# A change to a kernel

A Trainium2 kernel in raw Bass. Each change is traced through the code before it is run; then its result is given, and at the end why.

## The inputs

From the reference program:

~~~python
kernel_name = 'mk_gps_d1_gnn_r8_39b3cf'
~~~

The reference program's inputs, by name, type and shape:

~~~text
x: float32 [1250, 512]
src: int32 [20000]
dst: int32 [20000]
L0_gnn_W1: float32 [512, 512]
L0_gnn_b1: float32 [512]
L0_gnn_gamma: float32 [512]
L0_gnn_beta: float32 [512]
L0_gnn_W2: float32 [512, 512]
L0_gnn_b2: float32 [512]
L0_mix_Wq: float32 [512, 512]
L0_mix_bq: float32 [512]
L0_mix_Wk: float32 [512, 512]
L0_mix_bk: float32 [512]
L0_mix_Wv: float32 [512, 512]
L0_mix_bv: float32 [512]
L0_mix_Wo: float32 [512, 512]
L0_mix_bo: float32 [512]
L0_ffn_router_w: float32 [64, 512]
L0_ffn_w1: float32 [256, 512]
L0_ffn_b1: float32 [256]
L0_ffn_w2: float32 [512, 256]
L0_ffn_b2: float32 [512]
~~~

## The kernel

This version passes the check below. Parts that the changes do not touch are left out, as marked.

~~~python
from contextlib import ExitStack
import concourse.bass as bass
from concourse import mybir
F32 = mybir.dt.float32
F32R = mybir.dt.float32r
BF16 = mybir.dt.bfloat16
FP16 = mybir.dt.float16
I32 = mybir.dt.int32
U32 = mybir.dt.uint32
ALU = mybir.AluOpType
ACT = mybir.ActivationFunctionType
AX_X = mybir.AxisListType.X
P = 128
KIB = 1024
class Chain:
    def __init__(self, eng, sem):
        self.eng, self.sem, self.n = eng, sem, 0
    def __call__(self, ins):
        self.n = self.n + 1
        ins.then_inc(self.sem, 1)
        self.eng.wait_ge(self.sem, self.n)
def gps_layer(nc, x, src, dst, W1, b1, gamma, beta, W2, b2, WqT, bq, WkT, bk, WvT, bv, WoT, bo,
              rwT, w1T, fb1, w2T, fb2, out):
    T, D = x.shape
    NB = -(-T // P)
    TP = NB * P
    LAST = T - (NB - 1) * P
    KC = D // P
    H = 8
    DH = D // H
    NPAIR = H // 2
    TILES = [(c, min(512, TP - c)) for c in range(0, TP, 512)]
    KTILES = [(c, min(512, T - c)) for c in range(0, T, 512)]
    CW = T + 1
    CTILES = [(c, min(512, CW - c)) for c in range(0, CW, 512)]
    NT = len(TILES)
    E = src.shape[0]
    EP = max(p for p in range(1, P + 1) if E % p == 0)
    EC = E // EP
    SC = 4 * P
    NSC = -(-E // SC) + NB
    NSC += NSC % 2
    NCH = 4 * NSC
    NE = rwT.shape[1]
    F = w1T.shape[1]
    FC = F // P
    CAP = 512
    NG = H * NB
    EPS_K, EPS_LN = 1e-6, 1e-5
    q_dram = nc.dram_tensor("q_scratch", [2, D, TP], F32, kind="Internal").ap()
    k_dram = nc.dram_tensor("k_scratch", [2, D, TP], F32, kind="Internal").ap()
    v_dram = nc.dram_tensor("v_scratch", [P, H, NB * P], F32, kind="Internal").ap()
    e_dram = nc.dram_tensor("edge_scratch", [P * NCH, 2], I32, kind="Internal").ap()
    with ExitStack() as ctx:
        def sb(name, shape, dt):
            return ctx.enter_context(nc.sbuf_tensor(name, shape, dt))
        def sem(name):
            return ctx.enter_context(nc.semaphore(name))
        ident = sb("ident", [P, P], F32)
        ones_m = sb("ones_m", [P, P], F32)
        mask_a = sb("mask_a", [P, P], F32)
        mask_b = sb("mask_b", [P, P], F32)
        head_ones = sb("head_ones", [P, P], F32)
        before = sb("before", [P, P], F32)
        iota_f = sb("iota_f", [P, P], F32)
        iota_h = sb("iota_h", [P, TP], FP16)
        ln_mv = sb("ln_mv", [P, NB, 2], F32)
        ln_st = sb("ln_st", [P, NB, 6], F32)
        rstd = sb("rstd", [P, NB], F32)
        nt_a = sb("nt_a", [P, NB], F32)
        nt_i = sb("nt_i", [P, NB], I32)
        rowsum = sb("rowsum", [P, NG], F32)
# ... lines 73 to 75 left out
        deg = sb("deg", [P, NB], F32)
# ... lines 77 to 89 left out
        def at(name, kib, shape, dt):
            return nc.alloc_sbuf_tensor_at(name, shape, dt, offset=arena_base + int(kib * KIB))
        H1 = at("H1", 177, [P, NB, D], F32)
        VV = at("VV", 0, [P, H, NB, P], F32R)
        XT = [at("xt_hi", 40, [P, KC, TP], F32R), at("xt_lo", 60, [P, KC, TP], F32R)]
        WH = [[at(f"w{r}_{'hl'[k]}", 80 + 16 * r + 8 * k, [P, KC, D], F32R) for k in range(2)] for r in range(2)]
        WRAW = [at(f"wraw{r}", 112 + 8 * r, [P, KC, D], F32) for r in range(2)]
        X = at("X", 128, [P, NB, D], F32)
        QF = [at(f"qf{r}", 128 + 15 * r, [P, TP], F32) for r in range(2)]
        QH = [at(f"qh{r}", 133 + 15 * r, [P, TP], F32R) for r in range(2)]
        QL = [at(f"ql{r}", 138 + 15 * r, [P, TP], F32R) for r in range(2)]
# ... lines 101 to 120 left out
        QS = [at(f"qs{r}", 0 + 20 * r, [P, 2, TP], F32R) for r in range(2)]
        KS = [at(f"ks{r}", 10 + 20 * r, [P, TP], F32R) for r in range(2)]
        VS = [at(f"vs{r}", 15 + 20 * r, [P, NB, P], F32R) for r in range(2)]
        PT = [[at(f"pt{r}{'hl'[k]}", 40 + 20 * r + 10 * k, [P, NB, 2 * P], F32R) for k in range(2)] for r in range(2)]
        SN = [at(f"sn{r}", 80 + 5 * r, [P, T], F32) for r in range(2)]
        PR = [at(f"pr{r}", 90 + 5 * r, [P, TP], F32) for r in range(2)]
        OP = at("OP", 100, [P, NPAIR, TP], F32)
        OM = at("OM", 120, [P, NPAIR, TP], F32)
        ON = [at("on_hi", 40, [P, NPAIR, TP], F32R), at("on_lo", 60, [P, NPAIR, TP], F32R)]
        WO = [at("wo_hi", 0, [P, KC, D], F32R), at("wo_lo", 8, [P, KC, D], F32R)]
        WO_RAW = at("wo_raw", 140, [P, KC, D], F32)
# ... lines 132 to 134 left out
        ACC = at("ACC", 157, [P, NB, D], F32)
        CT = at("CT", 105, [P, NB, TP], F32)
        CTR = at("CTR", 105, [P, NB, TP], F32R)
        OHS = [at(f"ohs{r}", 80 + 2.5 * r, [P, TP], BF16) for r in range(8)]
        OHD = [at(f"ohd{r}", 28 + 0.25 * r, [P, P], BF16) for r in range(8)]
        e_load = at("e_load", 24, [P, NCH, 2], I32)
        e_df = at("e_df", 26, [P, NCH], F32)
        oh_dist = [at(f"oh_dist{r}", 16 + 2.5 * r, [P, TP], BF16) for r in range(2)]
        e_sf = at("e_sf", 27, [P, NCH], F32)
        HS = [at("hs_hi", 60, [P, NB, D], F32R), at("hs_lo", 80, [P, NB, D], F32R)]
        G = at("G", 16, [P, KC, TP], F32)
        roots_t = at("roots_t", 100, [1, TP], F32)
        dinv_all = at("dinv_all", 36, [P, TP], F32)
        GR = [at("gr_hi", 177, [P, KC, TP], F32R), at("gr_lo", 16, [P, KC, TP], F32R)]
# ... lines 149 to 153 left out
        XN = [at(f"xn{r}", kib, [P, D], F32) for r, kib in enumerate((36, 38, 3, 5))]
        X2T = [at("x2t_hi", 177, [P, KC, TP], F32R), at("x2t_lo", 40, [P, KC, TP], F32R)]
        RW_RAW = at("rw_raw", 0, [P, KC, NE], F32)
        RW = [at("rw_hi", 1, [P, KC, NE], F32R), at("rw_lo", 2, [P, KC, NE], F32R)]
# ... lines 158 to 162 left out
        LG = at("LG", 100, [P, NB, NE], F32)
        EL = at("EL", 102.5, [P, NB, NE], F32)
        MK = at("MK", 29, [P, NB, NE], F32)
        MR = at("MR", 31.5, [P, NB, NE], F32)
# ... lines 167 to 170 left out
        HF = at("HF", 105, [P, FC, TP], F32)
        HFH = [at("hf_hi", 115, [P, FC, TP], F32R), at("hf_lo", 125, [P, FC, TP], F32R)]
        PS = ctx.enter_context(nc.psum_tensor("PS", [P, 8, 512], F32))
# ... lines 174 to 234 left out
        xr_in = sem("xr_in")
        xr_b = sem("xr_b")
        wo_ps = sem("wo_ps")
        acc_done = sem("acc_done")
        e_ready = sem("e_ready")
        oh_dve = sem("oh_dve")
        oh_dist_done = sem("oh_dist_done")
        oh_act = sem("oh_act")
        ct_ps = sem("ct_ps")
        ct_add = sem("ct_add")
        ct_ready = [sem("ct_ready_even"), sem("ct_ready_odd")]
        dd_ready = sem("dd_ready")
        dr_ps = sem("dr_ps")
        dr_done = sem("dr_done")
        hs_hi = sem("hs_hi")
        hs_lo = sem("hs_lo")
        g_ps = sem("g_ps")
# ... lines 252 to 285 left out
        def blk(b):
            return slice(b * P, (b + 1) * P)
        PARTS = [(0, 4), (4, NB)]
        def pt_banks(b0, b1):
            return ps_flat[:, 3 * 512 + b0 * P:3 * 512 + b1 * P].rearrange("p (b t) -> p b t", b=b1 - b0)
        def row_bcast(v):
            return v.rearrange("(a n) -> a n", a=1).to_broadcast([P, v.shape[0]])
        def w_view(w):
            return w.rearrange("(c p) n -> p c n", p=P)
        @block.sync
        def _(sp):
# ... lines 297 to 316 left out
            def load_head(h, slot):
                rows = bass.ds(h * DH, DH)
                for half in range(2):
                    part = slice(half * DH, (half + 1) * DH)
                    sp.dma_start(QS[slot][part, :, :].bitcast(F32),
                                 q_dram[:, rows, :].rearrange("l d t -> d l t")).then_inc(stack_in[slot], 16)
                    sp.dma_start(KS[slot][part, :].bitcast(F32), k_dram[half, rows, :]).then_inc(stack_in[slot], 16)
                sp.dma_start(VS[slot][:, :, :].bitcast(F32).rearrange("p b d -> p (b d)"),
                             v_dram[:, bass.ds(h, 1), :].rearrange("p a n -> p (a n)")).then_inc(stack_in[slot], 16)
            sp.wait_ge(v_lo, NB)
            sp.dma_start(v_dram, VV[:, :, :, :].bitcast(F32).rearrange("p h b d -> p h (b d)")).then_inc(v_out, 16)
# ... lines 328 to 361 left out
        def _(gp):
            link = Chain(gp, pool)
            nc.gpsimd.memset(X[:, NB - 1, :], 0.0).then_inc(x_pad, 1)
            nc.gpsimd.memset(e_fill[:, :], -1).then_inc(fill_set, 1)
            nc.gpsimd.memset(ones_c[:, :], 1.0)
            nc.gpsimd.memset(ones_m[:, :], 1.0)
# ... lines 368 to 376 left out
            nc.gpsimd.affine_select(out=ident[:, :], in_=ident[:, :], compare_op=ALU.not_equal, fill=1.0,
                                    base=0, pattern=[[-1, P]], channel_multiplier=1)
            nc.gpsimd.affine_select(out=before[:, :], in_=before[:, :], compare_op=ALU.is_gt, fill=0.0,
                                    base=0, pattern=[[1, P]], channel_multiplier=-1)
            nc.gpsimd.iota(iota_f[:, :], pattern=[[1, P]], base=0, channel_multiplier=0,
                           allow_small_or_imprecise_dtypes=True)
            nc.gpsimd.iota(iota_h[:, :], pattern=[[1, TP]], base=0, channel_multiplier=0,
                           allow_small_or_imprecise_dtypes=True).then_inc(const_done, 1)
            gp.wait_ge(fill_out, 64)
            gp.wait_ge(scat_ready, 1)
            for c in range(EC):
                nc.gpsimd.indirect_dma_start(
                    out=e_dram, out_offset=bass.IndirectOffsetOnAxis(ap=pos_i[:, c:c + 1], axis=0),
                    in_=pairs[:, c, :], in_offset=None).then_inc(scat_done, 16)
            gp.wait_ge(edges_placed, 1)
            gp.wait_ge(h1_done, NB)
            gp.wait_ge(ks_ps, 1)
            gp.wait_ge(qk_out[0], 32 * NPAIR)
            gp.wait_ge(qk_out[1], 32 * NPAIR)
            nc.gpsimd.memset(ACC[:, NB - 1, :], 0.0).then_inc(x_pad, 1)
            gp.wait_ge(x_pad, 2)
            gp.dma_start(ACC[:, 0:NB - 1, :], x[0:(NB - 1) * P, :].rearrange("(b p) d -> p b d", p=P)).then_inc(xr_in, 16)
# ... lines 399 to 404 left out
            nc.gpsimd.affine_select(out=head_rows[:, :], in_=head_rows[:, :], compare_op=ALU.is_ge, fill=0.0,
                                    base=DH - 1, pattern=[[-1, D]], channel_multiplier=DH).then_inc(head_rows_done, 1)
            gp.wait_ge(xr_in, 48)
            nc.gpsimd.tensor_tensor(ACC[:, :, :], ACC[:, :, :], bo_all[:, None, :].to_broadcast([P, NB, D]),
                                    ALU.add).then_inc(xr_b, 1)
            for p in range(NPAIR - 1):
                gp.wait_ge(o_out, NB * (p + 1))
                nc.gpsimd.tensor_tensor(OP[:, p, :], OP[:, p, :], OM[:, p, :], ALU.add).then_inc(o_sum, 1)
            gp.wait_ge(wo_lo, 1)
            gp.wait_ge(xr_b, 1)
            nc.gpsimd.memset(CT[:, 7:NB, :], 0.0)
            gp.wait_ge(o_sum, NPAIR)
            nc.gpsimd.memset(CT[:, 3:7, :], 0.0)
            gp.wait_ge(on_lo, NPAIR * NT)
            link(nc.gpsimd.memset(CT[:, 0:3, :], 0.0))
            for b in range(NB):
                nc.gpsimd.tensor_copy(CT[:, b, b * P:(b + 1) * P], ident[:, :]).then_inc(ct_add, 1)
        def one(ap3):
            return ap3.rearrange("p a d -> p (a d)")
        @block.scalar
        def _(act):
            def xt_high(b):
                act.wait_ge(xt_ps, b + 1)
                nc.scalar.activation(XT[0][:, :, bass.ds(b * P, P)],
                                     PS[:, bass.ds(b % 2, 1), :].rearrange("p a (c t) -> p (a c) t", c=KC),
                                     ACT.Copy).then_inc(xt_hi, 1)
            def v_high(b):
                act.wait_ge(v_biased, b + 1)
                nc.scalar.activation(VV[:, :, bass.ds(b, 1), 0:DH].rearrange("p h a d -> p (h a) d"),
                                     vt[:, bass.ds(b % 2, 1), :].rearrange("p a (h d) -> p (a h) d", h=H),
                                     ACT.Copy).then_inc(v_hi, 1)
            xt_high(0)
            xt_high(1)
            for n in range(2):
                act.wait_ge(w_in[n], 16)
                nc.scalar.activation(WH[n][0][:, :, :], WRAW[n][:, :, :], ACT.Copy).then_inc(w_hi, 1)
            with act.Fori(0, NB - 2) as b:
                v_high(b)
# ... lines 443 to 445 left out
            for n in range(2):
                act.wait_ge(w_in[n + 2], 16)
                act.wait_ge((v_ps, h1_ps)[n], NB)
                nc.scalar.activation(WH[n][0][:, :, :], WRAW[n][:, :, :], ACT.Copy).then_inc(w_hi, 1)
            act.wait_ge(bias_in, 16 * 7)
            act.wait_ge(xn_ready, NB)
            act.wait_ge(xt_ps, NB)
            for j in range(2 * NPAIR):
# ... lines 454 to 459 left out
                for t, (c0, w) in enumerate(TILES):
# ... lines 461 to 463 left out
                    nc.scalar.activation(QH[j % 2][:, c0:c0 + w], PS[:, n % 4, 0:w], ACT.Relu,
                                         bias=bias).then_inc(qk_act, 1)
            def exp_step(p, i):
                g = p * (2 * NB) + i
                act.wait_ge(s_neg, g + 1)
                if not (first(p) and i < 2):
                    act.wait_ge(pt_ps, g * 2 - 2)
                nc.scalar.activation(PR[i % 2][:, 0:T], SN[i % 2][:, :], ACT.Exp, scale=-1.0,
                                     bias=negmax[:, i % 2:i % 2 + 1],
                                     accum_out=rowsum[:, bass.ds(g, 1)]).then_inc(p_exp, 1)
            def hi_step(p, i):
                g = p * (2 * NB) + i
                if i % 2 == 0 and not (first(p) and i < 4):
                    act.wait_ge(av_done, p * NB + i // 2 - 1)
                for part, (b0, b1) in enumerate(PARTS):
                    act.wait_ge(pt_ps, g * 2 + (part + 1))
                    nc.scalar.activation(PT[i // 2 % 2][0][:, b0:b1, (i % 2) * P:(i % 2 + 1) * P], pt_banks(b0, b1),
                                         ACT.Copy).then_inc(pt_hi, 1)
            def out_step(p, k):
                a, m = ((OP, OM) if k < NB // 2 else (OM, OP))
                cols = slice((k % (NB // 2)) * 2 * P, (k % (NB // 2) + 1) * 2 * P)
                act.wait_ge(av_done, p * NB + k + 1)
                keep, move = ((slice(0, DH), slice(DH, P)) if k < NB // 2 else (slice(DH, P), slice(0, DH)))
                nc.scalar.activation(one(OP[keep, bass.ds(p, 1), cols]), PS[keep, 6 + k % 2, 0:2 * P], ACT.Copy)
                nc.scalar.activation(one(OM[keep, bass.ds(p, 1), cols]), PS[move, 6 + k % 2, 0:2 * P],
                                     ACT.Copy).then_inc(o_out, 1)
            def first(p):
                return type(p) is int and p == 0
# ... lines 492 to 512 left out
            act.wait_ge(wo_in, 16)
            nc.scalar.activation(WO[0][:, :, :], WO_RAW[:, :, :], ACT.Copy).then_inc(wo_hi, 1)
            act.wait_ge(rt_ps, 1)
            nc.scalar.activation(sums_t[:, :], ps_flat[0:H, 3 * 512:3 * 512 + TP], ACT.Copy).then_inc(rt_done, 1)
            act.wait_ge(av_done, NG // 2)
            for t, (c0, w) in enumerate(TILES):
                for p in range(NPAIR):
                    act.wait_ge(on_f, NPAIR * t + p + 1)
                    nc.scalar.activation(ON[0][:, p, c0:c0 + w], OP[:, p, c0:c0 + w], ACT.Copy).then_inc(on_hi, 1)
            def one_hot(i, par, wait=True):
                nc.scalar.activation(oh_dist[par][:, 0:T], iota_h[:, 0:T], ACT.Abs, scale=-1.0,
                                     bias=e_sf[:, bass.ds(i * 4 + 3, 1)]).then_inc(oh_dist_done, 1)
                act.wait_ge(oh_dist_done, i + 1)
                if wait:
                    act.wait_ge(ct_ps, i - 1)
                nc.scalar.activation(OHS[4 * par + 3][:, 0:T], oh_dist[par][:, 0:T], ACT.Relu, scale=-1.0,
                                     bias=ones_m[:, 0:1]).then_inc(oh_act, 1)
            act.wait_ge(e_ready, 1)
            one_hot(0, 0, wait=False)
            one_hot(1, 1, wait=False)
            act.wait_ge(w2_in, 32)
            nc.scalar.activation(W2H[0][:, :, :], W2_RAW[:, :, :], ACT.Copy).then_inc(w2_hi, 1)
            with act.Fori(1, NSC // 2) as k:
                one_hot(k * 2, 0)
                one_hot(k * 2 + 1, 1)
            act.wait_ge(ct_add, NB + NSC)
            act.wait_ge(dd_ready, 1)
            for b in range(NB):
                if b % 2 == 0:
                    nc.scalar.activation(CTR[:, b, :], CT[:, b, :], ACT.Copy).then_inc(ct_ready[0], 1)
                nc.scalar.activation(HS[0][:, b, :], H1[:, b, :], ACT.Copy, scale=dinv[:, b:b + 1]).then_inc(hs_hi, 1)
                if b == 0:
                    act.wait_ge(rt_ps, 2)
                    nc.scalar.activation(roots_t[:, :], ps_flat[0:1, 5 * 512:5 * 512 + TP], ACT.Copy).then_inc(rt_done, 1)
                if 2 <= b < 2 + NT:
                    c0, w = TILES[b - 2]
                    act.wait_ge(dr_ps, b - 1)
                    nc.scalar.activation(dinv_all[:, c0:c0 + w], PS[:, 6 + (b - 2) % 2, 0:w], ACT.Copy).then_inc(dr_done, 1)
            act.wait_ge(hs_lo, NB)
            for c in range(KC):
                act.wait_ge(bn_done, max(c, 1))
                scale, bias = small[:, c:c + 1], small[:, KC + c:KC + c + 1]
                nc.scalar.activation(GR[0][:, c, :], G[:, c, :], ACT.Relu, scale=scale, bias=bias)
                nc.scalar.activation(G[:, c, :], G[:, c, :], ACT.Relu, scale=scale, bias=bias).then_inc(gr_relu, 1)
            act.wait_ge(g_ps, KC * NT)
            with act.Fori(0, NB) as b:
                act.wait_ge(h2_b, b + 1)
                nc.scalar.activation(one(H2[0][:, bass.ds(b, 1), :]), one(ht[:, bass.ds(b % 2, 1), :]), ACT.Copy,
                                     scale=dinv[:, bass.ds(b, 1)]).then_inc(h2_hi, 1)
            act.wait_ge(f_in, 64)
            for raw, hi in ((RW_RAW, RW[0]), (F1_RAW, F1[0]), (F2_RAW, F2[0])):
                nc.scalar.activation(hi[:, :, :], raw[:, :, :], ACT.Copy).then_inc(f_hi, 1)
            def x2t_high(b):
                act.wait_ge(x2t_ps, b + 1)
                nc.scalar.activation(X2T[0][:, :, blk(b)], PS[:, 2 + b % 2, :].rearrange("p (c t) -> p c t", c=KC),
                                     ACT.Copy).then_inc(x2t_hi, 1)
            def gelu(t, f):
                n, (c0, w) = FC * t + f, TILES[t]
                act.wait_ge(u_ps, n + 1)
                nc.scalar.activation(HF[:, f, c0:c0 + w], PS[:, (6, 7, 0)[n % 3], 0:w], ACT.Gelu,
                                     bias=fb1_sb[:, f:f + 1]).then_inc(u_gelu, 1)
                act.wait_ge(u_gelu, n + 1)
                nc.scalar.activation(HFH[0][:, f, c0:c0 + w], HF[:, f, c0:c0 + w], ACT.Copy).then_inc(u_hi, 1)
            for b in range(8):
                x2t_high(b)
# ... lines 578 to 590 left out
        def _(ve):
            V = nc.vector
            link = Chain(ve, dve)
            def rsqrt(out_t, in_t, n):
                t, ti = nt_a[:, 0:n], nt_i[:, 0:n]
                link(V.tensor_scalar(ti, in_t.bitcast(I32), 1, None, ALU.logical_shift_right))
                link(V.tensor_scalar(out_t.bitcast(I32), ti, float(-0x5F3759DF), -1.0, ALU.add, ALU.mult))
                for _ in range(3):
                    link(V.scalar_tensor_tensor(t, out_t, -0.5, out_t, ALU.mult, ALU.mult))
                    link(V.tensor_tensor(t, t, in_t, ALU.mult))
                    link(V.scalar_tensor_tensor(out_t, t, 1.5, out_t, ALU.add, ALU.mult))
# ... lines 602 to 615 left out
            def layernorm_1(b0, b1):
                layernorm(b0, b1, lambda b: X[:, b, :], lambda b: X[:, b, :], lambda b: None,
                          lambda b: ve.wait_ge(x_in[b], 16), xn_ready)
            layernorm_1(0, 2)
            layernorm_1(2, 6)
            def weight_low(n):
                ve.wait_ge(w_hi, n + 1)
                V.tensor_tensor(WH[n % 2][1][:, :, :], WRAW[n % 2][:, :, :], WH[n % 2][0][:, :, :].bitcast(F32),
                                ALU.subtract).then_inc(w_lo, 1)
            def xt_low(b):
                ve.wait_ge(xt_hi, b + 1)
                V.tensor_tensor(XT[1][:, :, bass.ds(b * P, P)],
                                PS[:, bass.ds(b % 2, 1), :].rearrange("p a (c t) -> p (a c) t", c=KC),
                                XT[0][:, :, bass.ds(b * P, P)].bitcast(F32), ALU.subtract).then_inc(xt_lo, 1)
            def v_bias(b):
                ve.wait_ge(v_ps, b + 1)
                V.tensor_tensor(one(vt[:, bass.ds(b % 2, 1), :]), one(PS[:, bass.ds(b % 2 + 2, 1), :]), bv_all[:, :],
                                ALU.add).then_inc(v_biased, 1)
            def h1_bias(b):
                ve.wait_ge(h1_ps, b + 1)
                V.tensor_tensor(one(H1[:, bass.ds(b, 1), :]), one(PS[:, bass.ds(b % 2 + 4, 1), :]), b1_all[:, :],
                                ALU.add).then_inc(h1_done, 1)
            def v_low(b):
                ve.wait_ge(v_hi, b + 1)
                V.tensor_tensor(VV[:, :, bass.ds(b, 1), DH:P].rearrange("p h a d -> p (h a) d"),
                                vt[:, bass.ds(b % 2, 1), :].rearrange("p a (h d) -> p (a h) d", h=H),
                                VV[:, :, bass.ds(b, 1), 0:DH].rearrange("p h a d -> p (h a) d").bitcast(F32),
                                ALU.subtract).then_inc(v_lo, 1)
# ... lines 644 to 652 left out
            def bucket_total(b):
                V.tensor_scalar(e_mask[:, :], e_bf[:, :], iota_f[0:EP, b:b + 1], None, ALU.is_equal, ALU.add,
                                accum_out=e_tot[0:EP, b:b + 1]).then_inc(etot_ready, 1)
# ... lines 656 to 681 left out
            def edge_offsets():
                ve.wait_ge(epre_ready, 1)
                link(V.tensor_copy(e_cnti[:, :], PS[:, 7, 64:64 + NB]))
                link(V.tensor_scalar(e_cnt[:, :], e_cnti[:, :], float(SC - 1), None, ALU.add))
                link(V.tensor_copy(e_cnti[:, :], e_cnt[:, :]))
                link(V.tensor_scalar(e_cnti[:, :], e_cnti[:, :], 9, None, ALU.logical_shift_right))
                link(V.tensor_copy(e_nsc[:, :], e_cnti[:, :]))
                link(V.tensor_tensor_scan(e_end[:, :], ones_c[:, 0:NB], e_nsc[:, :], 0.0, ALU.mult, ALU.add))
                link(V.tensor_tensor(e_base[:, :], e_end[:, :], e_nsc[:, :], ALU.subtract))
                link(V.tensor_scalar(e_base[:, :], e_base[:, :], float(SC), -1.0, ALU.mult, ALU.add))
                link(V.tensor_tensor(e_base[:, :], PS[:, 7, 0:NB], e_base[:, :], ALU.add))
                link(V.memset(e_pos[:, :], 0.0))
            def edge_bucket(b):
                link(V.tensor_scalar(e_mask[:, :], e_bf[:, :], iota_f[0:EP, b:b + 1], None, ALU.is_equal))
                link(V.tensor_tensor_scan(e_cum[:, :], ones_c[0:EP, 0:EC], e_mask[:, :], 0.0, ALU.mult, ALU.add))
                link(V.scalar_tensor_tensor(e_cum[:, :], e_cum[:, :], e_base[0:EP, b:b + 1], e_mask[:, :],
                                            ALU.add, ALU.mult))
                link(V.tensor_tensor(e_pos[:, :], e_pos[:, :], e_cum[:, :], ALU.add))
            def edge_places():
                link(V.tensor_copy(e_tmp[:, :], e_pos[:, :]))
                link(V.tensor_scalar(pos_i[:, :], e_tmp[:, :], 2, P - 1, ALU.logical_shift_right, ALU.bitwise_and))
                link(V.tensor_scalar(pos_i[:, :], pos_i[:, :], float(NCH), None, ALU.mult))
                link(V.tensor_scalar(e_bkt[:, :], e_tmp[:, :], 9, 2, ALU.logical_shift_right, ALU.logical_shift_left))
                link(V.tensor_tensor(pos_i[:, :], pos_i[:, :], e_bkt[:, :], ALU.add))
                link(V.tensor_scalar(e_tmp[:, :], e_tmp[:, :], 3, None, ALU.bitwise_and))
                link(V.tensor_tensor(pos_i[:, :], pos_i[:, :], e_tmp[:, :], ALU.add))
                link(V.tensor_scalar(pairs[:, :, 0], e_dst[:, :], P - 1, None, ALU.bitwise_and))
                V.tensor_copy(pairs[:, :, 1], e_src[:, :]).then_inc(scat_ready, 1)
            def superchunk_offsets():
                link(V.memset(e_acc[:, :], 0.0))
                for b in range(NB):
                    link(V.scalar_tensor_tensor(e_acc[:, :], iota_f[0:1, 0:NSC], e_end[0:1, b:b + 1], e_acc[:, :],
                                                ALU.is_ge, ALU.add))
                link(V.tensor_scalar(e_acc[:, :], e_acc[:, :], float(NB - 1), float(TP), ALU.min, ALU.mult))
                V.tensor_copy(bkt_row[:, :], e_acc[:, :]).then_inc(edges_placed, 1)
                ve.wait_ge(edges_placed, 1)
            EDGE_J = (NB + 1) // 2
# ... lines 719 to 737 left out
            def first(p):
                return type(p) is int and p == 0
            def neg_step(p, i):
                g = p * (2 * NB) + i
                ve.wait_ge(s_ready, g + 1)
                if not (first(p) and i < 2):
                    ve.wait_ge(p_exp, g - 1)
                V.tensor_scalar(SN[i % 2][:, :], ps_flat[:, 0:T], negr[:, bass.ds(g, 1)], None, ALU.mult, ALU.min,
                                accum_out=negmax[:, i % 2:i % 2 + 1]).then_inc(s_neg, 1)
            def lo_step(p, i):
                g = p * (2 * NB) + i
                q = slice((i % 2) * P, (i % 2 + 1) * P)
                for part, (b0, b1) in enumerate(PARTS):
                    ve.wait_ge(pt_hi, g * 2 + (part + 1))
                    V.tensor_tensor(PT[i // 2 % 2][1][:, b0:b1, q], pt_banks(b0, b1),
                                    PT[i // 2 % 2][0][:, b0:b1, q].bitcast(F32), ALU.subtract).then_inc(pt_lo, 1)
            def att_steps(p):
                for i in range(2 * NB):
                    neg_step(p, i)
                    if i > 0:
                        lo_step(p, i - 1)
                    elif not first(p):
                        lo_step(p - 1, 2 * NB - 1)
# ... lines 761 to 772 left out
            def normalise(t, p):
                n, (c0, w) = NPAIR * t + p, TILES[t]
                ve.wait_ge(r_ps, n + 1)
                V.tensor_tensor(OP[:, p, c0:c0 + w], PS[:, n % 3, 0:w], OP[:, p, c0:c0 + w], ALU.mult).then_inc(on_f, 1)
            def normal_low(t, p):
                n, (c0, w) = NPAIR * t + p, TILES[t]
                ve.wait_ge(on_hi, n + 1)
                V.tensor_tensor(ON[1][:, p, c0:c0 + w], OP[:, p, c0:c0 + w], ON[0][:, p, c0:c0 + w].bitcast(F32),
                                ALU.subtract).then_inc(on_lo, 1)
            steps = [(t, p) for t in range(NT) for p in range(NPAIR)]
            for n, (t, p) in enumerate(steps):
                normalise(t, p)
                if n == 1:
                    ve.wait_ge(wo_hi, 1)
                    V.tensor_tensor(WO[1][:, :, :], WO_RAW[:, :, :], WO[0][:, :, :].bitcast(F32),
                                    ALU.subtract).then_inc(wo_lo, 1)
                if n > 0:
                    normal_low(*steps[n - 1])
            normal_low(*steps[-1])
            ve.wait_ge(edges_back, 16)
            V.tensor_copy(e_df[:, :], e_load[:, :, 0])
            V.tensor_copy(e_sf[:, :], e_load[:, :, 1]).then_inc(e_ready, 1)
            ve.wait_ge(e_ready, 1)
            ve.wait_ge(r_ps, NPAIR * NT)
            for oh in OHS:
                V.memset(oh[:, T:CW], 1.0)
            ct_flat = CT[:, :, :].rearrange("p b t -> p (b t)")
            def one_hots(i, par, wait=True):
                if wait:
                    ve.wait_ge(ct_ps, i - 1)
                for j in range(4):
                    col = bass.ds(i * 4 + j, 1)
                    if j < 3:
                        V.tensor_scalar(OHS[4 * par + j][:, 0:T], iota_h[:, 0:T], e_sf[:, col], None, ALU.is_equal)
                    V.tensor_scalar(OHD[4 * par + j][:, :], iota_h[:, 0:P], e_df[:, col], None,
                                    ALU.is_equal).then_inc(oh_dve, 1)
            def add_counts(i, par):
                off = ve.value_load(bkt_row[0:1, bass.ds(i, 1)], min_val=0, max_val=(NB - 1) * TP)
                ve.wait_ge(ct_ps, i + 1)
                ve.wait_ge(ct_add, i + NB)
                V.tensor_tensor(ct_flat[:, bass.ds(off, CW)], ps_flat[:, par * 2048:par * 2048 + CW],
                                ct_flat[:, bass.ds(off, CW)], ALU.add).then_inc(ct_add, 1)
            one_hots(0, 0, wait=False)
            one_hots(1, 1, wait=False)
            ve.wait_ge(xr_b, 1)
            with ve.Fori(0, NB) as b:
                ve.wait_ge(wo_ps, b + 1)
                V.tensor_tensor(one(ACC[:, bass.ds(b, 1), :]), one(PS[:, bass.ds(b % 4 + 4, 1), :]),
                                one(ACC[:, bass.ds(b, 1), :]), ALU.add).then_inc(acc_done, 1)
            ve.wait_ge(ct_add, NB)
            add_counts(0, 0)
            one_hots(2, 0)
# ... lines 825 to 828 left out
                one_hots(k * 2 + 2, 0)
                add_counts(k * 2 + 1, 1)
            one_hots(NSC - 1, 1)
            add_counts(NSC - 2, 0)
            add_counts(NSC - 1, 1)
            ve.wait_ge(ct_add, NB + NSC)
            link(V.tensor_scalar(deg[:, :], CT[:, :, T], 1.0, None, ALU.add))
            rsqrt(dinv[:, :], deg[:, :], NB)
            V.tensor_copy(deg[:, :], dinv[:, :]).then_inc(dd_ready, 1)
            for b in range(NB):
                if b % 2 == 1:
                    V.tensor_copy(CTR[:, b, :], CT[:, b, :]).then_inc(ct_ready[1], 1)
                ve.wait_ge(hs_hi, b + 1)
                V.scalar_tensor_tensor(HS[1][:, b, :], H1[:, b, :], dinv[:, b:b + 1], HS[0][:, b, :].bitcast(F32),
                                       ALU.mult, ALU.subtract).then_inc(hs_lo, 1)
            ve.wait_ge(w2_hi, 1)
            V.tensor_tensor(W2H[1][:, :, :], W2_RAW[:, :, :], W2H[0][:, :, :].bitcast(F32), ALU.subtract).then_inc(w2_lo, 1)
            ve.wait_ge(dr_done, NT)
            def channel_stats(c):
                for t, (c0, w) in enumerate(TILES):
                    n = NT * c + t
                    ve.wait_ge(g_ps, n + 1)
                    V.tensor_tensor(G[:, c, c0:c0 + w], PS[:, n % 8, 0:w], dinv_all[:, c0:c0 + w],
                                    ALU.mult).then_inc(g_done, 1)
                ve.wait_ge(g_done, NT * (c + 1))
                for t, (c0, w) in enumerate(KTILES):
                    last = V.bn_stats(ln_st[:, t, :], G[:, c, c0:c0 + w])
                link(last)
                link(V.bn_aggr(ln_mv[:, c, :], ln_st[:, 0:NT, :]))
            def batch_norm(c0, c1):
                c, cb = slice(c0, c1), slice(KC + c0, KC + c1)
                link(V.tensor_scalar(var_c[:, c], ln_mv[:, c, 1], EPS_LN, None, ALU.add))
                rsqrt(rstd[:, c], var_c[:, c], c1 - c0)
                link(V.tensor_tensor(small[:, c], gamma_sb[:, c], rstd[:, c], ALU.mult))
                link(V.tensor_tensor(small[:, cb], ln_mv[:, c, 0], small[:, c], ALU.mult))
                V.tensor_tensor(small[:, cb], beta_sb[:, c], small[:, cb], ALU.subtract).then_inc(bn_done, 1)
            def relu_low(c):
                ve.wait_ge(gr_relu, c + 1)
                V.tensor_tensor(GR[1][:, c, :], G[:, c, :], GR[0][:, c, :].bitcast(F32), ALU.subtract).then_inc(gr_lo, 1)
            channel_stats(0)
            channel_stats(1)
# ... lines 870 to 878 left out
            def h2_bias(b):
                ve.wait_ge(h2_ps, b + 1)
                V.tensor_tensor(one(ht[:, bass.ds(b % 2, 1), :]), one(PS[:, bass.ds((b + 4) % 8, 1), :]), b2_all[:, :],
                                ALU.add).then_inc(h2_b, 1)
            def h2_low(b):
                ve.wait_ge(h2_hi, b + 1)
                V.scalar_tensor_tensor(one(H2[1][:, bass.ds(b, 1), :]), one(ht[:, bass.ds(b % 2, 1), :]),
                                       dinv[:, bass.ds(b, 1)], one(H2[0][:, bass.ds(b, 1), :]).bitcast(F32),
                                       ALU.mult, ALU.subtract).then_inc(h2_lo, 1)
            h2_bias(0)
            h2_bias(1)
# ... lines 890 to 898 left out
            def x2_add(b):
                ve.wait_ge(a2_ps, b + 1)
                V.scalar_tensor_tensor(ACC[:, b, :], PS[:, (6, 7, 0, 1)[b % 4], :], dinv[:, b:b + 1], ACC[:, b, :],
                                       ALU.mult, ALU.add).then_inc(x2_done, 1)
            def x2t_low(b):
                ve.wait_ge(x2t_hi, b + 1)
                V.tensor_tensor(X2T[1][:, :, blk(b)], PS[:, 2 + b % 2, :].rearrange("p (c t) -> p c t", c=KC),
                                X2T[0][:, :, blk(b)].bitcast(F32), ALU.subtract).then_inc(x2t_lo, 1)
            def layernorm_2(b0, b1):
                layernorm(b0, b1, lambda b: ACC[:, b, :], lambda b: XN[b % 4][:, :],
                          lambda b: ve.wait_ge(x2t_ps, b - 3) if b >= 4 else None,
                          lambda b: ve.wait_ge(x2_done, b + 1), xn2_ready)
            def hidden_low(t):
                c0, w = TILES[t]
                for f in range(FC):
                    ve.wait_ge(u_hi, FC * t + f + 1)
                    V.tensor_tensor(HFH[1][:, f, c0:c0 + w], HF[:, f, c0:c0 + w], HFH[0][:, f, c0:c0 + w].bitcast(F32),
                                    ALU.subtract).then_inc(u_lo, 1)
# ... lines 917 to 977 left out
        def _(pe):
            MM = nc.tensor.matmul
            def product(out_t, pairs_t):
                steps = [(a[i], b[j]) for a, b in pairs_t for i, j in ((0, 0), (0, 1), (1, 0))]
                for s, (l, r) in enumerate(steps):
                    last = MM(out_t, l, r, start=s == 0, stop=s == len(steps) - 1)
                return last
            pe.wait_ge(const_done, 1)
            def transpose_x(b):
                pe.wait_ge(xn_ready, b + 1)
                if b >= 2:
                    pe.wait_ge(xt_lo, b - 1)
                for c in range(KC):
                    last = nc.tensor.transpose(PS[:, b % 2, c * P:(c + 1) * P], X[:, b, c * P:(c + 1) * P], ident[:, :])
                last.then_inc(xt_ps, 1)
# ... lines 993 to 1011 left out
            def key_sums(j):
                pe.wait_ge(qk_act, NT * (j + 1))
                for b in range(NB):
                    g = 2 * NB * (j - NPAIR) + b
                    last = MM(PS[:, 6, g:g + NB + 1:NB], QF[j % 2][:, blk(b)], head_ones[:, DH - 1:DH + 1],
                              start=True, stop=True)
                if j == 2 * NPAIR - 1:
                    last.then_inc(ks_ps, 1)
                else:
                    last.then_inc(ks_read, 1)
# ... lines 1022 to 1035 left out
            def first(p):
                return type(p) is int and p == 0
            def scores(p, i):
                s = i // NB
                if i % NB == 0:
                    pe.wait_ge(stack_in[s], (p + 1) * 80)
                if not (first(p) and i == 0):
                    pe.wait_ge(s_neg, p * (2 * NB) + i)
                for part in range(2):
                    for t, (c0, w) in enumerate(KTILES):
                        last = MM(PS[:, t, 0:w], QS[s][:, part, blk(i % NB)], KS[s][:, c0:c0 + w],
                                  start=part == 0, stop=part == 1)
                last.then_inc(s_ready, 1)
            def transposes(p, i):
                g = p * (2 * NB) + i
                pe.wait_ge(p_exp, g + 1)
                for part, (b0, b1) in enumerate(PARTS):
                    if not (first(p) and i == 0):
                        pe.wait_ge(pt_lo, g * 2 - (1 - part))
                    for b in range(b0, b1):
                        last = nc.tensor.transpose(PS[:, 3 + b // 4, b % 4 * P:(b % 4 + 1) * P], PR[i % 2][:, blk(b)],
                                                   ident[:, :])
                    last.then_inc(pt_ps, 1)
            def values(p, k, half):
                if half == 0:
                    pe.wait_ge(pt_lo, p * (4 * NB) + 4 * (k + 1))
                    if not (first(p) and k < 2):
                        pe.wait_ge(o_out, p * NB + k - 1)
                for b in range(half * NB // 2, (half + 1) * NB // 2):
                    for part in range(2):
                        last = MM(PS[:, 6 + k % 2, 0:2 * P], VS[k // (NB // 2)][:, b, :], PT[k % 2][part][:, b, :],
                                  start=b == 0 and part == 0, stop=b == NB - 1 and part == 1)
                if half == 1:
                    last.then_inc(av_done, 1)
            def att_steps(p):
                for i in range(2 * NB):
                    scores(p, i)
                    if i > 0:
                        transposes(p, i - 1)
                    elif not first(p):
                        transposes(p - 1, 2 * NB - 1)
                    k, half = ((i - 3) // 2, 0) if i % 2 else ((i - 4) // 2, 1)
                    if k >= 0:
                        values(p, k, half)
                    elif not first(p):
                        values(p - 1, k + NB, half)
# ... lines 1082 to 1094 left out
            def spread_sums(t):
                c0, w = TILES[t]
                for p in range(NPAIR):
                    n = NPAIR * t + p
                    if n >= 3:
                        pe.wait_ge(on_f, n - 2)
                    MM(PS[:, n % 3, 0:w], head_rows[0:H, blk(p)], sums_t[:, c0:c0 + w], start=True, stop=True).then_inc(r_ps, 1)
            def project(t):
                pe.wait_ge(on_lo, NPAIR * (t + 1))
                for b in range(TILES[t][0] // P, (TILES[t][0] + TILES[t][1]) // P):
                    if b >= 4:
                        pe.wait_ge(acc_done, b - 3)
                    product(PS[:, 4 + b % 4, :], [([ON[l][:, c, blk(b)] for l in range(2)],
                                                   [WO[l][:, c, :] for l in range(2)]) for c in range(KC)]).then_inc(wo_ps, 1)
# ... lines 1109 to 1116 left out
            project(1)
            project(2)
            def counts(i, par, wait=True):
                if wait:
                    pe.wait_ge(ct_add, i + NB - 1)
                for j in range(4):
                    if j < 3:
                        pe.wait_ge(oh_dve, i * 4 + (j + 1))
                    else:
                        pe.wait_ge(oh_dve, i * 4 + 4)
                        pe.wait_ge(oh_act, i + 1)
                    for t, (c0, w) in enumerate(CTILES):
                        last = MM(PS[:, 4 * par + t, 0:w], OHD[4 * par + j][:, :], OHS[4 * par + j][:, c0:c0 + w],
                                  start=j == 0, stop=j == 3)
                last.then_inc(ct_ps, 1)
            pe.wait_ge(acc_done, NB)
            pe.wait_ge(on_f, NPAIR * NT)
            with pe.Fori(0, NSC // 2) as k:
                counts(k * 2, 0)
                counts(k * 2 + 1, 1)
            pe.wait_ge(ct_add, NB + NSC)
            pe.wait_ge(dd_ready, 1)
            for b in range(NB):
# ... lines 1140 to 1142 left out
            def spread_roots(t):
                c0, w = TILES[t]
                MM(PS[:, 6 + t % 2, 0:w], ones_m[0:1, :], roots_t[:, c0:c0 + w], start=True, stop=True).then_inc(dr_ps, 1)
            def agg1(n, b):
                c, (c0, w) = n // NT, TILES[n % NT]
                for l in range(2):
                    last = MM(PS[:, n % 8, 0:w], HS[l][:, b, c * P:(c + 1) * P], CTR[:, b, c0:c0 + w],
                              start=b == 0 and l == 0, stop=b == NB - 1 and l == 1)
                if b == NB - 1:
                    last.then_inc(g_ps, 1)
            for b in range(NB):
                pe.wait_ge(ct_ready[b % 2], b // 2 + 1)
                pe.wait_ge(hs_lo, b + 1)
                for n in range(2 * NT):
                    agg1(n, b)
                if b == 0:
                    spread_roots(0)
                    spread_roots(1)
# ... lines 1161 to 1169 left out
            def h2_part(b, c):
                for k, (i, j) in enumerate(((0, 0), (0, 1), (1, 0))):
                    last = MM(PS[:, (b + 4) % 8, :], GR[i][:, c, blk(b)], W2H[j][:, c, :],
                              start=c == 0 and k == 0, stop=c == KC - 1 and k == 2)
                if c == KC - 1:
                    last.then_inc(h2_ps, 1)
# ... lines 1176 to 1188 left out
            def agg2(b):
                if b < 4:
                    pe.wait_ge(h2_b, (3, 4, 5, 6)[b])
                else:
                    pe.wait_ge(x2_done, b - 3)
                for d in range(NB):
                    if b == 0:
                        pe.wait_ge(h2_lo, d + 1)
                    for l in range(2):
                        last = MM(PS[:, A2_BANKS[b % 4], :], CTR[:, d, blk(b)], H2[l][:, d, :],
                                  start=d == 0 and l == 0, stop=d == NB - 1 and l == 1)
                last.then_inc(a2_ps, 1)
            def transpose_x2(b):
                pe.wait_ge(xn2_ready, b + 1)
                if b >= 2:
                    pe.wait_ge(x2t_lo, b - 1)
                for c in range(KC):
                    last = nc.tensor.transpose(PS[:, 2 + b % 2, c * P:(c + 1) * P], XN[b % 4][:, c * P:(c + 1) * P],
                                               ident[:, :])
                last.then_inc(x2t_ps, 1)
            def logits(b):
                pe.wait_ge(x2t_lo, b + 1)
                if b == 0:
                    pe.wait_ge(f_lo, 3)
                product(PS[:, 4 + b // 8, b % 8 * NE:(b % 8 + 1) * NE],
                        [([X2T[l][:, c, blk(b)] for l in range(2)], [RW[l][:, c, :] for l in range(2)])
                         for c in range(KC)]).then_inc(lg_ps, 1)
            U_BANKS = (6, 7, 0)
            def hidden(t, f):
                n, (c0, w) = FC * t + f, TILES[t]
                pe.wait_ge(x2t_lo, (c0 + w) // P)
                if n >= 3:
                    pe.wait_ge(u_gelu, n - 2)
                else:
                    pe.wait_ge(x2_done, NB)
                product(PS[:, U_BANKS[n % 3], 0:w], [([F1[l][:, c, blk(f)] for l in range(2)],
                                                      [X2T[l][:, c, c0:c0 + w] for l in range(2)])
                                                     for c in range(KC)]).then_inc(u_ps, 1)
            def ffn_out(b):
                if b >= 3:
                    pe.wait_ge(y_done, b - 2)
                pe.wait_ge(u_lo, FC * (b // 4 + 1))
                product(PS[:, 1 + b % 3, :], [([HFH[l][:, f, blk(b)] for l in range(2)], [F2[l][:, f, :] for l in range(2)])
                                              for f in range(FC)]).then_inc(y_ps, 1)
# ... lines 1233 to 1273 left out
_TRANSPOSED = {'L0_mix_Wq', 'L0_mix_Wk', 'L0_mix_Wv', 'L0_mix_Wo', 'L0_ffn_router_w', 'L0_ffn_w1', 'L0_ffn_w2'}
_INS = ['x', 'src', 'dst', 'L0_gnn_W1', 'L0_gnn_b1', 'L0_gnn_gamma', 'L0_gnn_beta', 'L0_gnn_W2', 'L0_gnn_b2',
        'L0_mix_Wq', 'L0_mix_bq', 'L0_mix_Wk', 'L0_mix_bk', 'L0_mix_Wv', 'L0_mix_bv', 'L0_mix_Wo', 'L0_mix_bo',
        'L0_ffn_router_w', 'L0_ffn_w1', 'L0_ffn_b1', 'L0_ffn_w2', 'L0_ffn_b2']
def kernel(**inputs):
# ... lines 1279 to 1284 left out
    for name in _INS:
# ... lines 1286 to 1288 left out
        args.append(nc.dram_tensor(f"in_{name}_dram", a.shape, _mybir.dt.from_np(a.dtype), kind="ExternalInput").ap())
    x = inputs['x']
    out = nc.dram_tensor("out_0_dram", x.shape, _mybir.dt.float32, kind="ExternalOutput").ap()
# ... lines 1292 to 1295 left out
~~~

## The check

Each version is built for the chip and then run in the instruction-level simulator with its race detector on. The run must end, and the outputs must be finite and agree with the reference within bounds. A version can fail by a data race, a semaphore race, a deadlock, NaN or inf, wrong values, a read of memory that it has not written, or a refusal by the build. The simulator fills memory that was never written with NaN and refuses most reads of bytes that still belong to an earlier tile. The race detector takes semaphore waits and drains, with what follows from them, as order. Queue order serves between TensorE's matmuls and transposes, except in the row-tile case below; on another engine it does not order a compute instruction's write after an earlier compute instruction's read, whatever the distance. It also counts as data races, when nothing orders them, two engines on one PSUM bank and 32-partition quadrant, reads included; two matmuls from different row tiles of one tiling mode into one bank and quadrant; and two Pool instructions in which different Q7 cores both read or both write the same 16 partitions, the cores being counted from each operand's start partition. A wait on an engine's compute instruction covers its earlier compute instructions. Most reads of SBUF or PSUM bytes last written under another tensor's name are refused, padding included.

## Change 1, to the kernel above

~~~diff
--- before.py
+++ after.py
@@ -63,7 +63,8 @@
         head_ones = sb("head_ones", [P, P], F32)
         before = sb("before", [P, P], F32)
         iota_f = sb("iota_f", [P, P], F32)
-        iota_h = sb("iota_h", [P, TP], FP16)
+        iota_d = sb("iota_d", [P, P], FP16)
+        iota_s = sb("iota_s", [P, TP], FP16)
         ln_mv = sb("ln_mv", [P, NB, 2], F32)
         ln_st = sb("ln_st", [P, NB, 6], F32)
         rstd = sb("rstd", [P, NB], F32)
@@ -139,7 +140,7 @@
         OHD = [at(f"ohd{r}", 28 + 0.25 * r, [P, P], BF16) for r in range(8)]
         e_load = at("e_load", 24, [P, NCH, 2], I32)
         e_df = at("e_df", 26, [P, NCH], F32)
-        oh_dist = [at(f"oh_dist{r}", 16 + 2.5 * r, [P, TP], BF16) for r in range(2)]
+        e_half = at("e_half", 16, [P, NCH], F32)
         e_sf = at("e_sf", 27, [P, NCH], F32)
         HS = [at("hs_hi", 60, [P, NB, D], F32R), at("hs_lo", 80, [P, NB, D], F32R)]
         G = at("G", 16, [P, KC, TP], F32)
@@ -238,11 +239,11 @@
         acc_done = sem("acc_done")
         e_ready = sem("e_ready")
         oh_dve = sem("oh_dve")
-        oh_dist_done = sem("oh_dist_done")
         oh_act = sem("oh_act")
         ct_ps = sem("ct_ps")
         ct_add = sem("ct_add")
-        ct_ready = [sem("ct_ready_even"), sem("ct_ready_odd")]
+        ct_ready = sem("ct_ready")
+        deg_done = sem("deg_done")
         dd_ready = sem("dd_ready")
         dr_ps = sem("dr_ps")
         dr_done = sem("dr_done")
@@ -380,7 +381,9 @@
                                     base=0, pattern=[[1, P]], channel_multiplier=-1)
             nc.gpsimd.iota(iota_f[:, :], pattern=[[1, P]], base=0, channel_multiplier=0,
                            allow_small_or_imprecise_dtypes=True)
-            nc.gpsimd.iota(iota_h[:, :], pattern=[[1, TP]], base=0, channel_multiplier=0,
+            nc.gpsimd.iota(iota_d[:, :], pattern=[[1, P]], base=0, channel_multiplier=0,
+                           allow_small_or_imprecise_dtypes=True)
+            nc.gpsimd.iota(iota_s[:, :], pattern=[[1, TP]], base=-1, channel_multiplier=0,
                            allow_small_or_imprecise_dtypes=True).then_inc(const_done, 1)
             gp.wait_ge(fill_out, 64)
             gp.wait_ge(scat_ready, 1)
@@ -412,13 +415,14 @@
                 nc.gpsimd.tensor_tensor(OP[:, p, :], OP[:, p, :], OM[:, p, :], ALU.add).then_inc(o_sum, 1)
             gp.wait_ge(wo_lo, 1)
             gp.wait_ge(xr_b, 1)
-            nc.gpsimd.memset(CT[:, 7:NB, :], 0.0)
+            nc.gpsimd.memset(CT[:, 7:NB, :], 1.0)
             gp.wait_ge(o_sum, NPAIR)
-            nc.gpsimd.memset(CT[:, 3:7, :], 0.0)
+            nc.gpsimd.memset(CT[:, 3:7, :], 1.0)
             gp.wait_ge(on_lo, NPAIR * NT)
-            link(nc.gpsimd.memset(CT[:, 0:3, :], 0.0))
+            link(nc.gpsimd.memset(CT[:, 0:3, :], 1.0))
             for b in range(NB):
-                nc.gpsimd.tensor_copy(CT[:, b, b * P:(b + 1) * P], ident[:, :]).then_inc(ct_add, 1)
+                nc.gpsimd.affine_select(out=CT[:, b, 0:CW], in_=CT[:, b, 0:CW], compare_op=ALU.is_ge, fill=0.0,
+                                        base=-1 - b * P, pattern=[[1, CW]], channel_multiplier=-1).then_inc(ct_add, 1)
         def one(ap3):
             return ap3.rearrange("p a d -> p (a d)")
         @block.scalar
@@ -519,27 +523,23 @@
                 for p in range(NPAIR):
                     act.wait_ge(on_f, NPAIR * t + p + 1)
                     nc.scalar.activation(ON[0][:, p, c0:c0 + w], OP[:, p, c0:c0 + w], ACT.Copy).then_inc(on_hi, 1)
-            def one_hot(i, par, wait=True):
-                nc.scalar.activation(oh_dist[par][:, 0:T], iota_h[:, 0:T], ACT.Abs, scale=-1.0,
-                                     bias=e_sf[:, bass.ds(i * 4 + 3, 1)]).then_inc(oh_dist_done, 1)
-                act.wait_ge(oh_dist_done, i + 1)
+            def steps_up(i, par, wait=True):
                 if wait:
                     act.wait_ge(ct_ps, i - 1)
-                nc.scalar.activation(OHS[4 * par + 3][:, 0:T], oh_dist[par][:, 0:T], ACT.Relu, scale=-1.0,
-                                     bias=ones_m[:, 0:1]).then_inc(oh_act, 1)
+                for j in (2, 3):
+                    nc.scalar.activation(OHS[4 * par + j][:, 0:CW], iota_s[:, 0:CW], ACT.Sign,
+                                         bias=e_half[:, bass.ds(i * 4 + j, 1)]).then_inc(oh_act, 1)
             act.wait_ge(e_ready, 1)
-            one_hot(0, 0, wait=False)
-            one_hot(1, 1, wait=False)
+            steps_up(0, 0, wait=False)
+            steps_up(1, 1, wait=False)
             act.wait_ge(w2_in, 32)
             nc.scalar.activation(W2H[0][:, :, :], W2_RAW[:, :, :], ACT.Copy).then_inc(w2_hi, 1)
             with act.Fori(1, NSC // 2) as k:
-                one_hot(k * 2, 0)
-                one_hot(k * 2 + 1, 1)
+                steps_up(k * 2, 0)
+                steps_up(k * 2 + 1, 1)
             act.wait_ge(ct_add, NB + NSC)
             act.wait_ge(dd_ready, 1)
             for b in range(NB):
-                if b % 2 == 0:
-                    nc.scalar.activation(CTR[:, b, :], CT[:, b, :], ACT.Copy).then_inc(ct_ready[0], 1)
                 nc.scalar.activation(HS[0][:, b, :], H1[:, b, :], ACT.Copy, scale=dinv[:, b:b + 1]).then_inc(hs_hi, 1)
                 if b == 0:
                     act.wait_ge(rt_ps, 2)
@@ -791,21 +791,20 @@
             normal_low(*steps[-1])
             ve.wait_ge(edges_back, 16)
             V.tensor_copy(e_df[:, :], e_load[:, :, 0])
-            V.tensor_copy(e_sf[:, :], e_load[:, :, 1]).then_inc(e_ready, 1)
+            link(V.tensor_copy(e_sf[:, :], e_load[:, :, 1]))
+            V.tensor_scalar(e_half[:, :], e_sf[:, :], -1.0, 0.5, ALU.mult, ALU.add).then_inc(e_ready, 1)
             ve.wait_ge(e_ready, 1)
             ve.wait_ge(r_ps, NPAIR * NT)
-            for oh in OHS:
-                V.memset(oh[:, T:CW], 1.0)
             ct_flat = CT[:, :, :].rearrange("p b t -> p (b t)")
             def one_hots(i, par, wait=True):
                 if wait:
                     ve.wait_ge(ct_ps, i - 1)
                 for j in range(4):
                     col = bass.ds(i * 4 + j, 1)
-                    if j < 3:
-                        V.tensor_scalar(OHS[4 * par + j][:, 0:T], iota_h[:, 0:T], e_sf[:, col], None, ALU.is_equal)
-                    V.tensor_scalar(OHD[4 * par + j][:, :], iota_h[:, 0:P], e_df[:, col], None,
-                                    ALU.is_equal).then_inc(oh_dve, 1)
+                    if j < 2:
+                        V.tensor_scalar(OHS[4 * par + j][:, 0:CW], iota_s[:, 0:CW], e_sf[:, col], None, ALU.is_ge)
+                    V.tensor_scalar(OHD[4 * par + j][:, :], iota_d[:, :], e_df[:, col], 1.0 if j < 2 else 0.5,
+                                    ALU.is_equal, ALU.mult).then_inc(oh_dve, 1)
             def add_counts(i, par):
                 off = ve.value_load(bkt_row[0:1, bass.ds(i, 1)], min_val=0, max_val=(NB - 1) * TP)
                 ve.wait_ge(ct_ps, i + 1)
@@ -832,12 +831,13 @@
             add_counts(NSC - 2, 0)
             add_counts(NSC - 1, 1)
             ve.wait_ge(ct_add, NB + NSC)
-            link(V.tensor_scalar(deg[:, :], CT[:, :, T], 1.0, None, ALU.add))
+            link(V.tensor_tensor(deg[:, :], CT[:, :, T], CT[:, :, 0], ALU.subtract))
+            V.tensor_scalar(deg[:, :], deg[:, :], 1.0, None, ALU.max).then_inc(deg_done, 1)
+            ve.wait_ge(deg_done, 1)
             rsqrt(dinv[:, :], deg[:, :], NB)
             V.tensor_copy(deg[:, :], dinv[:, :]).then_inc(dd_ready, 1)
             for b in range(NB):
-                if b % 2 == 1:
-                    V.tensor_copy(CTR[:, b, :], CT[:, b, :]).then_inc(ct_ready[1], 1)
+                V.tensor_tensor(CTR[:, b, 0:TP - 1], CT[:, b, 1:TP], CT[:, b, 0:TP - 1], ALU.subtract).then_inc(ct_ready, 1)
                 ve.wait_ge(hs_hi, b + 1)
                 V.scalar_tensor_tensor(HS[1][:, b, :], H1[:, b, :], dinv[:, b:b + 1], HS[0][:, b, :].bitcast(F32),
                                        ALU.mult, ALU.subtract).then_inc(hs_lo, 1)
@@ -1120,11 +1120,9 @@
                 if wait:
                     pe.wait_ge(ct_add, i + NB - 1)
                 for j in range(4):
-                    if j < 3:
-                        pe.wait_ge(oh_dve, i * 4 + (j + 1))
-                    else:
-                        pe.wait_ge(oh_dve, i * 4 + 4)
-                        pe.wait_ge(oh_act, i + 1)
+                    pe.wait_ge(oh_dve, i * 4 + (j + 1))
+                    if j >= 2:
+                        pe.wait_ge(oh_act, i * 2 + (j - 1))
                     for t, (c0, w) in enumerate(CTILES):
                         last = MM(PS[:, 4 * par + t, 0:w], OHD[4 * par + j][:, :], OHS[4 * par + j][:, c0:c0 + w],
                                   start=j == 0, stop=j == 3)
@@ -1151,7 +1149,7 @@
                 if b == NB - 1:
                     last.then_inc(g_ps, 1)
             for b in range(NB):
-                pe.wait_ge(ct_ready[b % 2], b // 2 + 1)
+                pe.wait_ge(ct_ready, b + 1)
                 pe.wait_ge(hs_lo, b + 1)
                 for n in range(2 * NT):
                     agg1(n, b)
~~~

### Trace

1. The diff, hunk by hunk.
- `iota_h` is replaced by `iota_d` [P,P] and `iota_s` [P,TP], both FP16.
- `oh_dist` goes; `e_half` [P,NCH] F32 is placed at arena KiB 16.
- Semaphores: `oh_dist_done` goes, `ct_ready` becomes one semaphore, `deg_done` is new.
- Pool: two iotas, `iota_s` with `base=-1`, `const_done` on the last.
- Pool: CT is memset to 1.0; `affine_select` on `CT[:, b, 0:CW]` replaces the `ident` copy; `ct_add` +1 each.
- ScalarE: `steps_up` writes OHS slots 2 and 3 with `ACT.Sign`, `oh_act` +2 per superchunk; the even-b CTR copy goes.
- VectorE: `e_half` is written, the OHS memsets go, `one_hots` uses `is_ge` for j<2 and scales OHD by 0.5 for j≥2.
- VectorE: `deg` comes from CT columns T and 0; CTR columns 0:TP-1 are an in-place shifted difference.
- TensorE: new `oh_act` and `ct_ready` counts.

2. Shapes. X spans KiB 157 to 177 as ACC [P,NB,D] F32, XT is 20 KiB of [KC,TP], QF 5 KiB of TP floats. So TP = 1280, NB = 10, D = 512, NT = 3, and `TILES` = (0,512), (512,512), (1024,256). T lies in 1153..1279, since the passing code memsets `oh[:, T:CW]` inside TP columns. CT is 50 KiB, KiB 105 to 155.

3. Arithmetic. `iota_s[c]` = c-1, integers below 2048, exact in FP16. For j<2, OHS[c] = (c-1 ≥ src), so OHS[s+1]-OHS[s] = 1 only at s = src. For j≥2, Sign(c-1+0.5-src) is +1 when c-1 ≥ src and -1 otherwise, never 0; times 0.5 the difference is again 1 at s = src. Column T minus column 0: 1-0 or 0.5-(-0.5), one per edge. Padding slots hold -1, match no `iota_d` value and give a zero OHD row. The select keeps 1.0 where c-1-128b-p ≥ 0, whose difference is the identity, and column T minus column 0 gives the self-loop 1 for real nodes. Padding nodes (128b+p ≥ T) get 0, lifted by `max` with 1.0. Values agree for columns 0..T-1.

4. Columns from T on. At s = T, CTR = CT[T+1]-CT[T], with CT[T+1] still the memset 1.0: finite and nonzero. Further columns give 0. Before, column T held the degree count, also nonzero, and `bn_stats` uses `KTILES`, which stop at T. The garbage lands only in padding node T in both versions.

5. `e_half` at KiB 16, NCH floats, under 1 KiB since `e_df` has 1 KiB. The last earlier user is VS[0] (15 to 20), and WO lo ends at 16. VectorE writes it after `normal_low(*steps[-1])`, which waited on `on_hi`, behind ScalarE's `act.wait_ge(av_done, NG // 2)`. The read of `e_sf` is behind `link`. ScalarE reads after `act.wait_ge(e_ready, 1)`. The later user G is written after `g_ps`, which follows `oh_act` through TensorE. Ordered on both sides.

6. Semaphore counts. `oh_act` reaches 2i+1 after slot 2 and 2i+2 after slot 3; `i * 2 + (j - 1)` gives 1, 2 for i=0 and 3, 4 for i=1. `oh_dve` still counts 4 per superchunk, and the wait on OHD j covers OHS j before it. `act.wait_ge(ct_ps, i - 1)` guards both ScalarE rewrites: i=2 waits for counts(0). `ct_ready` reaches b+1 after block b, 10 at the last. The removed `oh_dist_done` wait guarded only `oh_dist`. No cycle appears.

7. ScalarE now also writes OHS[2] (KiB 85 to 87.5) and OHS[6] (95 to 97.5) without the `r_ps` wait VectorE had. These bytes were SN[1] and PR[1], whose last users precede `av_done`, which ScalarE waited on. The purpose of `r_ps` is `sums_t`, whose placement is left out; ScalarE waited `on_f` to NPAIR*NT, and each `normalise` waited `r_ps` n+1, so `r_ps` = 12 is covered for ScalarE as well.

8. Pool. `affine_select` reads what the memsets wrote; `link(nc.gpsimd.memset(CT[:, 0:3, :], 1.0))` covers all three. The ten selects all start at partition 0, so each core keeps its own partitions, and the blocks are disjoint. `add_counts` waits `ct_add` ≥ NB before its first read. `iota_d` and `iota_s` precede `const_done`.

9. `deg`. The subtract is linked, the `max` is followed by `ve.wait_ge(deg_done, 1)`, `rsqrt` links each step. These waits also order the reads of CT columns 0 and T before the CTR writes.

10. The shifted write. Output columns 0:1279 overlap input columns 1:1280 and 0:1279 of the same bytes. The Trainium skill ("VectorE: DVE Perf Modes") states that the overlap hazard comes from the two-port modes, which `tensor_tensor` cannot enter; the source lies one element above the destination, the safe direction for an ascending stream. Whether the builder refuses the overlap, the Trainium skill does not say. Across blocks: instruction b touches only row b, so neighbours share no bytes. The float32r output from VectorE matches `XT[1]` and `HS[1]` writes.

11. Who writes `CTR[:, b, 1279]` under the name CTR? Before, `CTR[:, b, :]` was copied in full, all 1280 columns, by ScalarE for even b and VectorE for odd b. Now the only writer is `V.tensor_tensor(CTR[:, b, 0:TP - 1], ...)`, columns 0..1278. Column 1279 was last written by the Pool memset under the name CT; the selects and `add_counts` reach only column T, and they too write as CT. CT and CTR are two tensors at the same offset 105.

12. Who reads it? `agg1` reads `CTR[:, b, c0:c0 + w]` with `TILES[n % NT]`. For b=0 the loop `for n in range(2 * NT)` runs n = 0..5; n=0 reads 0:512, n=1 reads 512:1024, both written as CTR, and n=2 reads 1024:1280, which includes column 1279. `agg2` with `blk(9)` reads 1152:1280 later as well. The check states that most reads of bytes last written under another tensor's name are refused, padding included. No printed line writes this column as CTR; the omitted TensorE lines write PSUM only, and the diff left the other omitted lines as they were, when the full copy made such a write needless. The read is refused at b=0, n=2.

13. Space: `iota_d` adds 256 bytes per partition before `arena_base`. The arena total cannot be formed, the lines are left out; H1 ends at KiB 197 of the arena, so a refusal for space is possible but not shown.

14. Weighing. The values, semaphore counts and orderings of steps 3 to 9 hold. A build refusal for the overlap or for space would come first but rests on unknown behaviour. The read of column 1279 of CTR happens on every schedule, at the third `agg1` matmul pair. The forecast is a refused read of bytes that belong to CT.

Verdict before the run: it reads memory that it has not written, or goes out of bounds (chance of passing: 10 in 100).

### Result

The version read memory that it had not written, or went out of bounds.

~~~text
RuntimeError: Attempt to read data for sbuf tensor CTR_112 (id: 100) accessed memory that's potentially conflicting with
  - CT_111 (line 92, 
~~~

## Trying a fix

Steps 11 and 12 found this: the refused read of `CTR_112` is TensorE's `agg1` read of column 1279, bytes that the conflicting `CT_111` still owns. The message is cut inside `CT_111`'s entry, after line 92, and prints no column.

~~~diff
--- before.py
+++ after.py
@@ -838,5 +838,7 @@
             V.tensor_copy(deg[:, :], dinv[:, :]).then_inc(dd_ready, 1)
             for b in range(NB):
-                V.tensor_tensor(CTR[:, b, 0:TP - 1], CT[:, b, 1:TP], CT[:, b, 0:TP - 1], ALU.subtract).then_inc(ct_ready, 1)
+                link(V.tensor_tensor(CTR[:, b, 0:TP - 1], CT[:, b, 1:TP], CT[:, b, 0:TP - 1], ALU.subtract))
+                V.tensor_tensor(CTR[:, b, TP - 1:TP], CT[:, b, TP - 1:TP], CT[:, b, TP - 1:TP],
+                                ALU.subtract).then_inc(ct_ready, 1)
                 ve.wait_ge(hs_hi, b + 1)
                 V.scalar_tensor_tensor(HS[1][:, b, :], H1[:, b, :], dinv[:, b:b + 1], HS[0][:, b, :].bitcast(F32),
~~~

The added subtract writes column 1279 as zero under the name CTR, so each row is owned whole before `agg1`. `link` orders this write after the shifted instruction's read of the same column as CT. `ct_ready` still rises once per block, now on the later instruction, which covers both writes. The `dve` count grows by 10 and no space is added. The remaining risk is a wrong value or a race that the refusal hid in the later stages. Chance of passing: 85 in 100.

The patched version passed the check.

The run confirms that a write of column TP-1 under the name CTR was all the check lacked; the patched version was not run on a chip. The patch cures the fault and keeps the change whole: the shifted subtract stays. The `link` is needed for the write after the read of the same column. No other printed place shows the slip.

## Why change 1 failed

The deciding rule is the check's own: most reads of bytes last written under another tensor's name are refused, padding included. The passing kernel was protected by its full-row copies into `CTR[:, b, :]`, even b on ScalarE and odd b on VectorE.

By the code, only the checker objects: the bytes hold a finite value (the memset's 1.0 if T is below TP-1), ordered before the read, and by the printed lines feed only padding nodes (chip not run).

The trace in hindsight. The forecast was right, and steps 11 and 12 decided it. Step 4 is false in "Further columns give 0": in the failing version columns T+1 to 1278 give 0, while column 1279 keeps the memset's 1.0, if T is below TP-1, so the garbage does not land "only in padding node T" but in padding node 1279 too. Its "in both versions" is false as well: the kernel before copied all of `ident` into the last block, so its columns beyond T held ones in the padding rows. Step 2 inferred the shapes from arena offsets and misplaced X, which the code puts at KiB 128 (ACC is the tensor at 157); steps 7, 12 and 13 rested on left-out lines. The results settle the doubts of steps 10 and 13: the build accepted the overlapping subtract and the space.

To carry over. When a change narrows the write into a tensor that shares its address with another tensor, compare the columns written under the new name with every reader's slices, padding columns included.
